# Transposes of the edge-count matrix for blocks 4 to 9 moved from PE and ACT to SP DMA transposes

A Trainium2 kernel in raw Bass, reviewed for correctness before it was run.

## The reference

~~~python
import numpy as np
import jax
import jax.numpy as jnp
def _softmax(x, axis=-1):
    return jax.nn.softmax(x, axis=axis)
def _gelu(x):
    return jax.nn.gelu(x, approximate=True)
def _silu(x):
    return jax.nn.silu(x)
def _sigmoid(x):
    return jax.nn.sigmoid(x)
def _layernorm(x, axis=-1, eps=1e-05):
    m = jnp.mean(x, axis=axis, keepdims=True)
    v = jnp.var(x, axis=axis, keepdims=True)
    return (x - m) / jnp.sqrt(v + eps)
def _scatter_add(tgt, idx, src, axis=0):
    return tgt.at[idx].add(src)
def _segment_sum(src, seg, n):
    return jax.ops.segment_sum(src, seg, n)
kernel_name = 'mk_gnn_ffn_d1_gnn_r8_03ea4a'
def setup_inputs(seed: int=0):
    np.random.seed(seed)
    _w = jnp.asarray
    def _rec_inputs():
        import jax
        import jax.numpy as jnp
        _gk = jax.random.key(seed)
        x = -0.0003019 + 1 * jax.random.normal(jax.random.fold_in(_gk, 1), (1250, 1024), jnp.float32)
        src = jax.random.randint(jax.random.fold_in(_gk, 2), (20000,), 0, 1250, jnp.int32)
        dst = jax.random.randint(jax.random.fold_in(_gk, 3), (20000,), 0, 1250, jnp.int32)
        _o = jnp.argsort(dst, stable=True)
        src = src[_o]
        dst = dst[_o]
        return (x, src, dst)
    x, src, dst = _rec_inputs()
    def _L0_gnn_setup():
        import jax, jax.numpy as jnp
        import numpy as np
        N = 2500
        E = 40000
        D_IN = 1024
        D_OUT = 1024
        key = jax.random.key(seed)
        k1, k2, k3, k4 = jax.random.split(key, 4)
        x = jax.random.normal(k1, (N, D_IN), dtype=jnp.float32)
        edge_index = jax.random.randint(k2, (2, E), 0, N, dtype=jnp.int64)
        W = jax.random.normal(k3, (D_OUT, D_IN), dtype=jnp.float32) * (1.0 / np.sqrt(D_IN))
        b = jax.random.normal(k4, (D_OUT,), dtype=jnp.float32) * 0.01
        return {'x': x, 'edge_index': edge_index, 'W': W, 'b': b}
    _L0_gnn_all = _L0_gnn_setup()
    _L0_gnn_in = {k: v for k, v in _L0_gnn_all.items() if k in ('W', 'b')}
    del _L0_gnn_all
    def _L0_ffn_setup():
        import jax, jax.numpy as jnp
        import numpy as np
        B, S, H = (8, 1024, 1024)
        FF = 512
        E = 8
        TOP_K = 2
        LN_EPS = 1e-12
        def _layernorm(x, w, b):
            mu = jnp.mean(x, axis=-1, keepdims=True)
            var = jnp.mean(jnp.square(x - mu), axis=-1, keepdims=True)
            return (x - mu) * jax.lax.rsqrt(var + LN_EPS) * w + b
        key = jax.random.key(seed)
        ks = jax.random.split(key, 8)
        sc_h = 1.0 / np.sqrt(H)
        sc_ff = 1.0 / np.sqrt(FF)
        return {'hidden_states': jax.random.normal(ks[0], (B, S, H), jnp.float32), 'router_w': jax.random.normal(ks[1], (E, H), jnp.float32) * sc_h, 'router_b': jnp.zeros((E,), jnp.float32), 'w1': jax.random.normal(ks[2], (E, FF, H), jnp.float32) * sc_h, 'b1': jax.random.normal(ks[3], (E, FF), jnp.float32) * 0.01, 'w2': jax.random.normal(ks[4], (E, H, FF), jnp.float32) * sc_ff, 'b2': jax.random.normal(ks[5], (E, H), jnp.float32) * 0.01, 'ln_w': jnp.ones((H,), jnp.float32), 'ln_b': jnp.zeros((H,), jnp.float32)}
    _L0_ffn_all = _L0_ffn_setup()
    _L0_ffn_in = {k: v for k, v in _L0_ffn_all.items() if k in ('router_w', 'router_b', 'w1', 'b1', 'w2', 'b2', 'ln_w', 'ln_b')}
    del _L0_ffn_all
    return {'x': x, 'src': src, 'dst': dst, 'L0_gnn_W': _L0_gnn_in['W'], 'L0_gnn_b': _L0_gnn_in['b'], 'L0_ffn_router_w': _L0_ffn_in['router_w'], 'L0_ffn_router_b': _L0_ffn_in['router_b'], 'L0_ffn_w1': _L0_ffn_in['w1'], 'L0_ffn_b1': _L0_ffn_in['b1'], 'L0_ffn_w2': _L0_ffn_in['w2'], 'L0_ffn_b2': _L0_ffn_in['b2'], 'L0_ffn_ln_w': _L0_ffn_in['ln_w'], 'L0_ffn_ln_b': _L0_ffn_in['ln_b']}
def reference(x, src, dst, L0_gnn_W, L0_gnn_b, L0_ffn_router_w, L0_ffn_router_b, L0_ffn_w1, L0_ffn_b1, L0_ffn_w2, L0_ffn_b2, L0_ffn_ln_w, L0_ffn_ln_b):
    import jax
    import jax.numpy as jnp
    def _L0_gnn_ref(x, edge_index, W, b):
        import jax, jax.numpy as jnp
        import numpy as np
        N = 2500
        E = 40000
        D_IN = 1024
        D_OUT = 1024
        num_nodes = x.shape[0]
        self_idx = jnp.arange(num_nodes, dtype=edge_index.dtype)
        ei = jnp.concatenate([edge_index, jnp.stack([self_idx, self_idx], axis=0)], axis=1)
        row, col = (ei[0], ei[1])
        h = jnp.einsum('nd,od->no', x, W) + b
        deg = jnp.zeros((num_nodes,), dtype=h.dtype).at[row].add(1.0)
        deg_inv_sqrt = deg ** (-0.5)
        norm = deg_inv_sqrt[row] * deg_inv_sqrt[col]
        msg = norm[:, None] * h[col]
        out = jax.ops.segment_sum(msg, row, num_segments=num_nodes)
        return out
    def _L0_ffn_ref(hidden_states, router_w, router_b, w1, b1, w2, b2, ln_w, ln_b):
        import jax, jax.numpy as jnp
        import numpy as np
        B, S, H = (8, 1024, 1024)
        FF = 512
        E = 8
        TOP_K = 2
        LN_EPS = 1e-12
        def _layernorm(x, w, b):
            mu = jnp.mean(x, axis=-1, keepdims=True)
            var = jnp.mean(jnp.square(x - mu), axis=-1, keepdims=True)
            return (x - mu) * jax.lax.rsqrt(var + LN_EPS) * w + b
        b, s, h = hidden_states.shape
        flat = hidden_states.reshape(-1, h)
        logits = flat @ router_w.T + router_b
        topk_vals, topk_idx = jax.lax.top_k(logits, TOP_K)
        topk_w = jax.nn.softmax(topk_vals, axis=-1)
        out = jnp.zeros_like(flat)
        n_exp = w1.shape[0]
        for e in range(n_exp):
            cw = jnp.sum(jnp.where(topk_idx == e, topk_w, 0.0), axis=-1)
            y = jax.nn.gelu(flat @ w1[e].T + b1[e], approximate=False)
            y = y @ w2[e].T + b2[e]
            out = out + y * cw[:, None]
        out = out.reshape(b, s, h) + hidden_states
        return _layernorm(out, ln_w, ln_b)
    edge_index = jnp.stack([src, dst])
    x = x + _L0_gnn_ref(_layernorm(x, axis=-1), edge_index, L0_gnn_W, L0_gnn_b)
    x = x + _L0_ffn_ref(_layernorm(x, axis=-1)[None], L0_ffn_router_w, L0_ffn_router_b, L0_ffn_w1, L0_ffn_b1, L0_ffn_w2, L0_ffn_b2, L0_ffn_ln_w, L0_ffn_ln_b)[0]
    return x
_drawn_inputs = setup_inputs
def setup_inputs(seed=0):
    import zlib
    import numpy as np
    out = dict(_drawn_inputs(seed))
    spreads = {'L0_ffn_router_b': (0.0, 0.1), 'L0_ffn_ln_w': (1.0, 0.2), 'L0_ffn_ln_b': (0.0, 0.1)}
    factors = {'L0_gnn_b': 2.852, 'L0_ffn_b1': 24.252, 'L0_ffn_b2': 8.0}
    for name, (base, spread) in spreads.items():
        noise = np.random.default_rng([zlib.crc32(name.encode()), seed]).standard_normal(out[name].shape)
        drawn = base * np.exp(spread * noise) if base else spread * noise
        out[name] = jnp.asarray(drawn.astype(out[name].dtype))
    for name, factor in factors.items():
        out[name] = (out[name] * factor).astype(out[name].dtype)
    return out
~~~

## The kernel before

This version passed the check below.

Parts that the change does not touch are left out, as marked.

~~~python
from contextlib import ExitStack
import concourse.bass as bass
from concourse import mybir
from concourse.alu_op_type import AluOpType as ALU
F32 = mybir.dt.float32
F16 = mybir.dt.float16
F8 = mybir.dt.float8e4
I32 = mybir.dt.int32
U32 = mybir.dt.uint32
ACT = mybir.ActivationFunctionType
AXX = mybir.AxisListType.X
ds = bass.ds
P = 128
N = 1250
NT = -(-N // P)
NP = NT * P
D = 1024
DK = D // P
HALF = 512
E = 20000
EP = P
ET = -(-E // EP)
BIG = 1000.0
NE = 8
FF = 512
FK = FF // P
PIECES = 8
STAGES = 4
NW = 4 * NT
WD = P // 4
WK = NT * WD
MAIN = 5
RING = 16
EXTRA = 2
ETP = ET + MAIN + EXTRA
NSTEP = -(-(ET - MAIN) // EXTRA)
SPLIT = 4096
WORD = 20
NWORD = NW // WORD
OHW = P + WK
COUNT_GROUPS = (0, 1, 2, 3), (4, 5, 6, 7), (8, 9)
NG = len(COUNT_GROUPS)
PART_1, PART_2 = (0, 1), (2,)
STEP_BLOCKS = (0, 1), (2, 3), (4,), (5,), (6,), (7,), (8,), (9,)
NORM_GROUPS = (0,), (1,), (2, 3, 4, 5), (6, 7, 8, 9)
QUARTERS = 4
AGAIN = 4
WSCALE = 256.0
EPS1 = 1e-5
EPS2 = 1e-12
CT = 3
CH = CT * P
CPE = -(-N // CH)
CAP = CPE * CH
NROW = NP + CH
MAXC = NE + 2 * N // CH + 2
EXACT16 = 2048
RANGE_CONSTS, PE_CONSTS, EDGE_CONSTS, ALL_CONSTS = 4, 7, 8, 15
LAST_GROUPS = (0, 1, 2, 3), (4, 5, 6, 7), (8, 9)
ACT_TILES = (0, 1), (4, 5), (8,)
ADDED = LAST_GROUPS[0]
WHOLE = LAST_GROUPS[1] + LAST_GROUPS[2]
BASE = 336
CPT = CAP // P
BIG_STEPS = (EXACT16 // EP - 1 - MAIN) // EXTRA + 1
assert NWORD * WORD == NW and (MAIN + (BIG_STEPS - 1) * EXTRA) * EP < EXACT16
assert CPE & (CPE - 1) == 0
FIRST = 0, 1
FIRST_CH = len(FIRST) * P
FIRST_TILES = 7
PLAN = 32
EARLY = 4
BY_PE = 2
W2AT = DK * FF
WB = 2 * PIECES * D
LO = PIECES * D
class Steps:
    def __init__(self, eng, sem):
        self.eng, self.sem, self.base, self.k = eng, sem, 0, 0
    def enter(self, base):
        self.base, self.k = base, 0
    def did(self, ins):
        self.k += 1
        ins.then_inc(self.sem, 1)
    def wait(self):
        self.eng.wait_ge(self.sem, self.base + self.k)
    def link(self, ins):
        self.did(ins)
        self.wait()
def build(nc, x, src, dst, dst_rows, wst, b, router_w, router_b, b1, b2, ln_w, ln_b,
          x2_rows, cw_rows, acc_rows, slot_table, out):
    ctx = ExitStack()
    with ctx:
        def sb(name, shape, dt):
            return ctx.enter_context(nc.sbuf_tensor(name, shape, dt))
        def sem(name):
            return ctx.enter_context(nc.semaphore(name))
        rows_and_counts = sb("rows_and_counts", [P, CT * D + NT * NP * 3 // 4], F32)
        early = rows_and_counts[:, 0:CT * D]
        counts = rows_and_counts[:, CT * D:]
# ... lines 101 to 110 left out
        at += D // 2
        raw_lo = early[:, at:at + NP // 2].bitcast(F16)
        assert at + NP // 2 <= CT * D
        ident = sb("ident", [P, P], F32)
        ident16 = sb("ident16", [P, P], F16)
# ... lines 116 to 134 left out
        wbuf1 = wbufs[:, WB:]
        ct_hi = counts[:, 0:NT * NP // 2].bitcast(F16)
        ct_lo = counts[:, NT * NP // 2:].bitcast(F8)
        at = 0
        step_from = counts[:, at:at + NSTEP]
# ... lines 140 to 149 left out
        at += 2 * NW
        bias_row = counts[0:1, 2 * NP:2 * NP + D]
        span_row = counts[:, at:at + 4 * NW]
        steps_f = span_row[:, 3 * NW:4 * NW]
# ... lines 154 to 160 left out
        words_f = counts[:, at:at + NWORD + 1]
        assert at + NWORD + 1 <= NP
        def strip_cols(w):
            at = NT * NP // 2 + w // 4 * (NP // 4) + w % 4 * 2 * MAIN
            return counts[:, at:at + 2 * MAIN]
        work = sb("work", [P, CT * D], F32)
        xn = work[:, 0:D]
# ... lines 168 to 201 left out
        def choice(r):
            return oh_all[:].bitcast(F16)[:, r * 2 * NE:(r + 1) * 2 * NE]
        carry = sb("carry", [P, NE], F32)
        slot_of = sb("slot_of", [P, NE], F32)
# ... lines 206 to 248 left out
        y_lo = counts[:, at:at + FK * CH // 2].bitcast(F16)
        assert at + FK * CH // 2 <= NT * NP * 3 // 4
        y_out = [work[:, i * D:(i + 1) * D] for i in range(CT)]
        b2_row = [wbuf1[:, 2 * PIECES * D + i * 2 * D:2 * PIECES * D + (i + 1) * 2 * D].bitcast(F32) for i in range(2)]
# ... lines 253 to 261 left out
        at = (RING + EXTRA) * OHW
        raw_counts = [wbuf1[:, at + i * 2 * NP:at + (i + 1) * 2 * NP].bitcast(F32) for i in range(2)]
        XT_AT = 2 * (NT - 2) * D
        at += 4 * NP
        raw16 = [wbuf1[:, at + i * NP:at + (i + 1) * NP] for i in range(2)]
        assert at + 2 * NP <= XT_AT
        xt = wbuf1[:, XT_AT:]
        w_hi, w_lo = e_hi[0], e_lo[0]
        hs = wbuf1
        ps = ctx.enter_context(nc.psum_tensor("ps", [P, 8 * HALF], F32))
        def bank(i, n=1):
            return ps[:, i * HALF:(i + n) * HALF]
        count_ps = [bank(0), bank(1)]
        raw_ps = [bank(2)[:, 0:WK], bank(7)[:, 0:WK]]
# ... lines 276 to 278 left out
        deg_lo_ps = misc_ps[:, 48:48 + NT]
        agg_ps = [bank(0, 2), bank(2, 2)]
        x2t_ps = bank(4, 2)
        router_ps = bank(6)
        rank_ps = bank(7)
        up_ps = [ps[:, c * HALF:c * HALF + CH] for c in range(FK)]
        x4_ps = [ps[:, (4 + i) * HALF:(4 + i) * HALF + CH] for i in range(2)]
        down_ps = [bank(6), bank(7)]
        act_step5 = sem("act_step5")
        agg_done = sem("agg_done")
        b_in = sem("b_in")
        bias_hi_done = sem("bias_hi_done")
        bias_in = sem("bias_in")
        bias_lo_done = sem("bias_lo_done")
        blank = sem("blank")
        chunks_done = sem("chunks_done")
        consts_done = sem("consts_done")
        consts_in = sem("consts_in")
        count_done = sem("count_done")
        count_hi_read = sem("count_hi_read")
        cols_done = sem("cols_done")
        lo_read = sem("lo_read")
        lo_turned = sem("lo_turned")
        raw32_done = sem("raw32_done")
        raw_lo_done = sem("raw_lo_done")
        cw_copied = sem("cw_copied")
        cw_done = sem("cw_done")
        cw_in = sem("cw_in")
        cw_stored = sem("cw_stored")
        deg_done = sem("deg_done")
        deg_sqrt = sem("deg_sqrt")
        deg_summed = sem("deg_summed")
        dis_done = sem("dis_done")
        down_done = sem("down_done")
        down_read = sem("down_read")
        dst_rows_in = sem("dst_rows_in")
        dve_step = sem("dve_step")
        dve_step3 = sem("dve_step3")
        dve_step4 = sem("dve_step4")
        dve_step5 = sem("dve_step5")
        e_lo_done = sem("e_lo_done")
        edges_in = sem("edges_in")
        finished = sem("finished")
# ... lines 322 to 343 left out
        raw_done = sem("raw_done")
        raw_read = sem("raw_read")
        ranges2_done = sem("ranges2_done")
        ranges_done = sem("ranges_done")
# ... lines 348 to 408 left out
        def stored(eng, r):
            eng.wait_ge(x2_first_stored, 16 * min(r, FIRST_TILES))
            eng.wait_ge(x2_stored, 16 * r + 16 * max(r - FIRST_TILES, 0))
        def words_of(eng):
            at = 2 * NW
            words = [eng.value_load(ranges[0:1, at + h:at + h + 1], min_val=0, max_val=2 ** WORD - 1) for h in range(NWORD)]
            return words, eng.value_load(ranges[0:1, at + NWORD:at + NWORD + 1], min_val=0, max_val=1)
        def extra_steps(eng, w):
            first = eng.value_load(ranges[0:1, w:w + 1], min_val=0, max_val=ET - 1)
            steps = eng.value_load(ranges[0:1, NW + w:NW + w + 1], min_val=0, max_val=SPLIT ** 2 - 1)
            return first, steps // SPLIT, steps % SPLIT
        block = ctx.enter_context(nc.Block())
        @block.gpsimd
        def _(pool):
# ... lines 423 to 521 left out
            def chunk(c, ahead=None, last=False):
# ... lines 523 to 547 left out
                for i in range(CT):
                    pool.wait_ge(y_ready, CT * c + (i + 1))
                    settle(pool)
                    g.indirect_dma_start(out=acc_rows, out_offset=bass.IndirectOffsetOnAxis(
                        ap=ids_out[:, i:i + 1].bitcast(U32), axis=0), in_=y_out[i], in_offset=None,
                        compute_op=ALU.add).then_inc(added[i], 16)
                    if last and i:
                        pool.wait_ge(added[i - 1], 16 * c + 16)
                        pool.sem_inc(last_adds, 1)
# ... lines 557 to 584 left out
        def _(sp):
# ... lines 586 to 603 left out
            for q in range(PIECES, PIECES + STAGES):
                piece(q, True)
            for dst_ap, src_ap in ((rw[:], router_w), (rb_row[:], router_b.partition_broadcast(P)), (b1t[:], b1),
                                   (lnw_row[:], ln_w.partition_broadcast(P))):
                sp.dma_start(dst_ap, src_ap).then_inc(consts_in, 16)
            sp.wait_ge(table_in, 1)
            slot_table_v = slot_table.rearrange("(e p t) o -> p e (t o)", e=NE, p=P)
            slot_ids_v = slot_ids[:].rearrange("p (e t) -> p e t", e=NE)
            sp.dma_start(slot_table_v, slot_ids_v).then_inc(consts_in, 16)
            sp.wait_ge(spare_in, 1)
            for i in range(CT):
                rows = slice(i * P, (i + 1) * P)
                sp.dma_start(x2_rows[rows, :], zero_row).then_inc(spare_in, 16)
                sp.dma_start(cw_rows[rows, :], zero_row[:, 0:NE]).then_inc(spare_in, 16)
                sp.dma_start(acc_rows[rows, :], zero_row).then_inc(spare_in, 16)
            sp.dma_start(b_row[:], ln_b.partition_broadcast(P)).then_inc(lnb_in, 16)
            for m in range(BY_PE, NT):
                at = m % 2 * 2 * D
                sp.wait_ge(xs_done, m + 1)
                sp.wait_ge(lin_done, m - 1)
                sp.dma_start_transpose(xt[:, at:at + 2 * D].rearrange("p (b k) -> p b k", k=P), xs).then_inc(xt_in, 16)
            sp.wait_ge(hs_lo_done, AGAIN)
            sp.dma_start(t[:, 0:AGAIN * D].rearrange("p (r d) -> p r d", d=D),
                         x[0:AGAIN * P, :].rearrange("(r p) d -> p r d", p=P)).then_inc(x_again0, 16)
            sp.wait_ge(hs_lo_done, NT)
            sp.dma_start(t[:, AGAIN * D:].rearrange("p (r d) -> p r d", d=D),
                         x[AGAIN * P:, :].rearrange("(r p) d -> p r d", p=P)).then_inc(x_again1, 16)
            for r in range(NT):
                rows = slice(CH + r * P, CH + (r + 1) * P)
                sp.wait_ge(xn_done, NT + r + 1)
                sp.dma_start(acc_rows[rows, :], xn).then_inc(x2_stored, 16)
                sp.wait_ge(xs_done, NT + r + 1)
                sp.dma_start(x2_rows[rows, :], xs.bitcast(F32)).then_inc(x2_first_stored if r < FIRST_TILES else x2_stored, 16)
                if r == FIRST_TILES + 1:
                    sp.wait_ge(scattered_first, 16 * 2 * FIRST_TILES)
                    sp.dma_start(ids_first[:], slot_table_v[:, 0, 0:len(FIRST)]).then_inc(ids_in, 16)
                if 2 <= r:
                    piece(PIECES + STAGES + r - 2, True)
            sp.wait_ge(cw_done, 1)
            sp.dma_start(cw_rows[CH:, :].rearrange("(r p) e -> p r e", p=P),
                         cw[:].rearrange("p (r e) -> p r e", e=NE)).then_inc(cw_stored, 16)
            sp.wait_ge(scattered, 16 * 2 * (NT - FIRST_TILES))
            sp.dma_start(ids[:], slot_table_v[:, 0, 0:CT]).then_inc(ids_in, 16)
# ... lines 647 to 658 left out
            for r in range(NT):
                sp.wait_ge(last_adds, sp.value_load(needs[0:1, r:r + 1], min_val=1, max_val=CT + 1))
                settle(sp)
                sp.dma_start(fin[r], acc_rows[CH + r * P:CH + (r + 1) * P, :]).then_inc(fin_in[r], 16)
            for n, r in enumerate(WHOLE):
                sp.wait_ge(finished, n + 1)
                sp.dma_start(out[r * P:(r + 1) * P, :], fin[r]).then_inc(out_stored, 16)
            sp.wait_ge(out_stored, 16 * NT)
        @block.scalar
        def _(act):
# ... lines 669 to 683 left out
            def norm_std(n):
                cs = slice(NORM_GROUPS[n][0], NORM_GROUPS[n][-1] + 1)
                act.wait_ge(var_done, n + 1)
                a.activation(std5[:, cs], var5[:, cs], ACT.Sqrt).then_inc(std_done, 1)
            def xs_hi(m):
                act.wait_ge(xn_done, m + 1)
                if m:
                    act.wait_ge(xt_done, min(m, BY_PE))
                if m > BY_PE:
                    act.wait_ge(xt_in, 16 * (m - BY_PE))
                a.activation(xs[:, 0:D], xn, ACT.Copy).then_inc(xs_hi_done, 1)
            def raw_out(w):
                m, j = w // 4, w % 4
                raw32, hi = [r[m % 2].rearrange("p (h d) -> p h d", d=P)[:, :, j * WD:(j + 1) * WD]
                             for r in (raw_counts, raw16)]
                strip = raw_ps[w % 2].rearrange("p (h d) -> p h d", d=WD)
                act.wait_ge(raw_done, w + 1)
                with act.If(big):
                    if m >= 2:
                        act.wait_ge(raw_lo_done, m - 1)
                    a.activation(raw32, strip, ACT.Copy).then_inc(raw32_done, 1)
                a.activation(hi, strip, ACT.Copy).then_inc(raw_read, 1)
            def count_hi(m, groups):
                for g in groups:
                    his = COUNT_GROUPS[g]
                    q, at = NG * m + g, m * NP + his[0] * P
                    act.wait_ge(count_done, q + 1)
                    a.activation(ct_hi[:, at:at + len(his) * P], count_ps[q % 2][:, 0:len(his) * P], ACT.Copy
                                 ).then_inc(count_hi_read, 1)
            def xt_hi(m):
                if m >= BY_PE:
                    return
                act.wait_ge(xt_done, m + 1)
                a.activation(xt[:, m % 2 * 2 * D:m % 2 * 2 * D + D], xt_ps, ACT.Copy).then_inc(xt_hi_done, 1)
            def h_out(m, lin_ps=lin_ps):
                act.wait_ge(lin_done, m + 1)
                a.activation(t[:, m * D:(m + 1) * D], lin_ps, ACT.Copy, scale=1.0 / WSCALE).then_inc(lin_read, 1)
            act.wait_ge(consts_done, RANGE_CONSTS + 1)
            a.activation(hold[:, 1:2], span[:, 7:8], ACT.Sqrt)
            act.wait_ge(b_in, 16)
            a.activation(bias2[0:1, :], bias_row, ACT.Copy, scale=WSCALE).then_inc(bias_hi_done, 1)
            weight_hi(0)
            norm_std(0)
            weight_hi(1)
            xs_hi(0)
# ... lines 729 to 738 left out
            norms = 2
            for m, blocks in enumerate(STEP_BLOCKS):
                windows = [4 * k + j for k in blocks for j in range(4)]
                if m:
                    h_out(m - 1)
                raw_out(windows[0])
                if norms < len(NORM_GROUPS) and m + 1 == NORM_GROUPS[norms][0]:
                    norm_std(norms)
                    norms += 1
                xs_hi(m + 1)
                if m:
                    raw_out(windows[1])
                    count_hi(blocks[0] - 1, PART_1)
                else:
                    weight_hi(6)
# ... lines 754 to 756 left out
                if m:
                    count_hi(blocks[0] - 1, PART_2)
                xt_hi(m + 1)
                for w in windows[3:6]:
                    raw_out(w)
                if len(blocks) == 2:
                    count_hi(blocks[0], PART_1)
                    raw_out(windows[6])
                    count_hi(blocks[0], PART_2)
                    raw_out(windows[7])
            h_out(NT - 3)
# ... lines 768 to 830 left out
            def chunk(c, e, split, first=False, last=False):
                if split is not None and not first:
                    for j in range(EARLY):
                        piece_hi(e, j, split)
# ... lines 835 to 839 left out
                if last:
                    return
                for j in range(DK):
                    turned(c + 1, j)
                    if split is not None and 2 <= j < 2 + PIECES - EARLY:
                        piece_hi(e, EARLY + j - 2, split)
            def next_bias(e, h, c0):
# ... lines 847 to 849 left out
            def expert(e, h, split):
                plan = act.value_load(plans[0:1, ds(e, 1)], min_val=0, max_val=PLAN ** 2 * 4 - 1)
                c0, c1 = plan // (4 * PLAN), plan // 4 % PLAN
                act.wait_ge(down_done, c0 * (2 * CT) + 1)
                if isinstance(e, int) and e == NE - 1:
                    settle(act)
                    c_last = act.value_load(last_chunk[:], min_val=NE - 1, max_val=MAXC - 3)
# ... lines 857 to 890 left out
            sums_of(0)
            for n, tiles in enumerate(LAST_GROUPS):
                cs = slice(tiles[0], tiles[-1] + 1)
                act.wait_ge(var5_done, n + 1)
# ... lines 895 to 904 left out
        def _(dve):
# ... lines 906 to 1057 left out
            def count_lo(m):
                with dve.If(big):
                    dve.wait_ge(spare_in, 1)
                    dve.wait_ge(raw_read, 4 * m + 4)
                    dve.wait_ge(raw32_done, 4 * m + 4)
                    v.tensor_tensor(raw_lo, raw_counts[m % 2], raw16[m % 2], ALU.subtract).then_inc(raw_lo_done, 1)
                    for g, his in enumerate(COUNT_GROUPS):
                        n, cs = len(his) * P, slice(m * NP + his[0] * P, m * NP + (his[-1] + 1) * P)
                        dve.wait_ge(lo_turned, NG * m + g + 1)
                        v.tensor_tensor(ct_lo[:, cs], count_ps[0][:, 0:n], zero_row[:, 0:n],
                                        ALU.subtract, saturate=False).then_inc(lo_read, 1)
# ... lines 1069 to 1260 left out
            st3.link(v.tensor_tensor(chunk_f[:], chunk_f[:], chunk_i[:], ALU.add))
            v.tensor_scalar(chunk_at[:], chunk_f[:], float(NE * CPE - 1), None, ALU.min).then_inc(chunks_done, 1)
            first_turned(3)
            dve.wait_ge(ranges2_done, 1)
# ... lines 1265 to 1303 left out
            def chunk(c, e, h, split, first=False, last=False):
                st4.enter(c * LINKS4)
                if split is not None and not first:
                    for j in range(EARLY):
                        piece_lo(e, j, split)
# ... lines 1309 to 1320 left out
                for i in range(CT):
                    for n in range(2):
# ... lines 1323 to 1332 left out
                        if not last:
                            turned(c + 1, k + 2)
                        if split is not None and 1 <= k <= PIECES - EARLY:
                            piece_lo(e, EARLY + k - 1, split)
                if last:
                    return
                dve.wait_ge(y_ready, c * CT + CT)
                v.tensor_copy(hold[:, 1:2], hold[:, 0:1]).then_inc(y_ready_b2, 1)
                if split is not None and not first:
                    add_lnb(e)
                    for r, at in ((0, 1), (NT - 3, NE - 2)):
                        if isinstance(e, int) and e == at:
                            add_lnb(r)
            LINKS4 = FK
            def expert(e, h, pair, split):
                plan = dve.value_load(plans[0:1, ds(e, 1)], min_val=0, max_val=PLAN ** 2 * 4 - 1)
                c0, c1 = plan // (4 * PLAN), plan // 4 % PLAN
                dve.wait_ge(b2_in[h], pair * 16 + 16)
                if isinstance(e, int) and e == NE - 1:
                    settle(dve)
                    c_last = dve.value_load(last_chunk[:], min_val=NE - 1, max_val=MAXC - 3)
# ... lines 1354 to 1382 left out
            def weigh(r):
                by_act = any(r in pair for pair in ACT_TILES)
                mean, centre = (minus5[:, r:r + 1], ALU.add) if by_act else (mv5[:, r, 0:1], ALU.subtract)
                v.scalar_tensor_tensor(fin[r], fin[r], mean, lnw_row[:], centre, ALU.mult).then_inc(weighed, 1)
            for n, tiles in enumerate(LAST_GROUPS):
                own = tiles
                if n < len(ACT_TILES):
# ... lines 1390 to 1423 left out
        def _(pe):
            mm = nc.tensor.matmul
            pe.wait_ge(consts_done, PE_CONSTS)
            pe.wait_ge(spans_cols, 1)
            for i, vv in enumerate((first_v, last_v)):
                for h in range(2):
                    ins = nc.tensor.transpose(misc_ps[:, (2 * i + h) * P:(2 * i + h + 1) * P], vv[:, h, :], ident[:])
# ... lines 1431 to 1436 left out
            def transposed(out, rows):
                for j in range(DK):
                    for h in range(2):
                        ins = mm(out[:, j * P:(j + 1) * P], rows[:, h * D + j * P:h * D + (j + 1) * P], ident16[:],
                                 start=(h == 0), stop=(h == 1), skip_group_check=True)
                return ins
            def turn(m):
                if m >= BY_PE:
                    return
                pe.wait_ge(xs_done, m + 1)
                if m:
                    pe.wait_ge(xt_lo_done, m)
                transposed(xt_ps, xs).then_inc(xt_done, 1)
            def count_window(w):
                m, j = w // 4, w % 4
                o = raw_ps[w % 2]
                if w >= 2:
                    pe.wait_ge(raw_read, w - 1)
                for u in range(MAIN):
                    n = w * MAIN + u
                    at = n % RING * OHW
                    pe.wait_ge(onehot_done, n + 1)
                    mm(o, onehots[:, at:at + P], onehots[:, at + P:at + OHW], start=(u == 0), stop=False,
                       skip_group_check=True).then_inc(onehot_used, 1)
                with pe.If(extras[w // WORD] // 2 ** (w % WORD) % 2):
                    _, s0, s1 = extra_steps(pe, w)
                    with pe.Fori(s0, s1) as i:
                        for u in range(EXTRA):
                            at = (RING + u) * OHW
                            pe.wait_ge(extra_done, i * EXTRA + (u + 1))
                            mm(o, onehots[:, at:at + P], onehots[:, at + P:at + OHW], start=False, stop=False,
                               skip_group_check=True).then_inc(extra_used, 1)
                mm(o[:, m * WD:(m + 1) * WD], ident16[:], ident16[:, j * WD:(j + 1) * WD], start=False, stop=False,
                   skip_group_check=True)
                mm(o[:, 0:1], zeros16, zeros16[:, 0:1], start=False, stop=True, skip_group_check=True).then_inc(raw_done, 1)
            def count_turn(m, groups):
                pe.wait_ge(raw_read, 4 * m + 4)
                for g in groups:
                    his, q = COUNT_GROUPS[g], NG * m + g
                    if q >= 2:
                        pe.wait_ge(count_hi_read, q - 1)
                    for i, hi in enumerate(his):
                        ins = mm(count_ps[q % 2][:, i * P:(i + 1) * P], raw16[m % 2][:, hi * P:(hi + 1) * P], ident16[:],
                                 start=True, stop=True)
                    ins.then_inc(count_done, 1)
            def count_turn_lo(m):
                with pe.If(big):
                    pe.wait_ge(raw_lo_done, m + 1)
                    pe.wait_ge(count_hi_read, NG * (m + 1))
                    for g, his in enumerate(COUNT_GROUPS):
                        if m + g:
                            pe.wait_ge(lo_read, NG * m + g)
                        for i, hi in enumerate(his):
                            ins = mm(count_ps[0][:, i * P:(i + 1) * P], raw_lo[:, hi * P:(hi + 1) * P], ident16[:],
                                     start=True, stop=True)
                        ins.then_inc(lo_turned, 1)
                    pe.wait_ge(lo_read, NG * (m + 1))
            def linear(m, quarter, out=lin_ps):
                if quarter == 0:
                    pe.wait_ge(xt_lo_done, min(m + 1, BY_PE))
                    if m >= BY_PE:
                        pe.wait_ge(xt_in, 16 * (m - BY_PE) + 16)
                    if m and out is lin_ps:
                        pe.wait_ge(lin_read, m)
                per = 2 * DK // QUARTERS
                for part in range(quarter * per, (quarter + 1) * per):
                    n, k = part // DK, part % DK
                    if m == 0 and n == 0:
                        pe.wait_ge(w_lo_done, k + 1)
                    at = m % 2 * 2 * D + k * P
# ... lines 1507 to 1512 left out
                    if k == DK - 1:
                        if m == 0 and n == 0:
                            pe.wait_ge(bias_in, 16)
                        ins = mm(o, ones16[0:2, :], bias2[0:2, n * HALF:(n + 1) * HALF], start=False, stop=True)
# ... lines 1517 to 1521 left out
            extras, big = words_of(pe)
            for m, blocks in enumerate(STEP_BLOCKS):
                windows = [4 * k + j for k in blocks for j in range(4)]
                count_window(windows[0])
                linear(m, 0)
                count_window(windows[1])
                if m:
                    count_turn(blocks[0] - 1, PART_1)
                linear(m, 1)
                count_window(windows[2])
                if m:
                    count_turn(blocks[0] - 1, PART_2)
                    count_turn_lo(blocks[0] - 1)
                turn(m + 1)
                if len(blocks) == 2:
                    count_window(windows[3])
                linear(m, 2)
                if len(blocks) == 2:
                    count_window(windows[4])
                    count_window(windows[5])
                    count_turn(blocks[0], PART_1)
                    count_window(windows[6])
                    count_turn(blocks[0], PART_2)
                    count_turn_lo(blocks[0])
                count_window(windows[-1])
                linear(m, 3)
            linear(NT - 2, 0)
            count_turn(NT - 1, PART_1)
            linear(NT - 2, 1)
            count_turn(NT - 1, PART_2)
            count_turn_lo(NT - 1)
            turn(NT - 1)
            pe.wait_ge(count_hi_read, NG * NT)
            for r in range(NT):
                for m in range(NT):
                    cs = slice(m * NP + r * P, m * NP + (r + 1) * P)
                    mm(misc_ps[:, r:r + 1], ct_hi[:, cs], ones16[:, 0:1], start=(m == 0), stop=(m == NT - 1),
                       skip_group_check=True)
            mm(deg_lo_ps, zeros16[:], zeros16[:, 0:NT], start=True, stop=False, skip_group_check=True)
            with pe.If(big):
                for r in range(NT):
                    for m in range(NT):
                        cs = slice(m * NP + r * P, m * NP + (r + 1) * P)
                        mm(deg_lo_ps[:, r:r + 1], ct_lo[:, cs], ones16[:, 0:1], start=False, stop=False,
                           skip_group_check=True)
            mm(deg_lo_ps, zeros16[:], zeros16[:, 0:NT], start=False, stop=True, skip_group_check=True).then_inc(deg_done, 1)
            linear(NT - 2, 2)
            linear(NT - 2, 3)
            for quarter in range(QUARTERS):
                linear(NT - 1, quarter, xt_ps)
            def aggregate(r, n):
                o = agg_ps[r % 2][:, n * HALF:(n + 1) * HALF]
                if r >= 2:
                    pe.wait_ge(var_done, len(NORM_GROUPS) + r - 1)
                for m in range(NT):
                    cs = slice(m * NP + r * P, m * NP + (r + 1) * P)
                    at = m * 2 * D + n * HALF
                    if r == 0:
                        pe.wait_ge(hs_lo_done, m + 1)
                    mm(o, ct_hi[:, cs], hs[:, at:at + HALF], start=(m == 0), stop=False, skip_group_check=True)
                    mm(o, ct_hi[:, cs], hs[:, D + at:D + at + HALF], start=False, stop=False, skip_group_check=True)
                with pe.If(big):
                    for m in range(NT):
                        cs = slice(m * NP + r * P, m * NP + (r + 1) * P)
                        at = m * 2 * D + n * HALF
                        mm(o, ct_lo[:, cs], hs[:, at:at + HALF], start=False, stop=False, skip_group_check=True)
# ... lines 1588 to 1605 left out
                pe.wait_ge(mask_done, 2 * r + 2)
                pe.wait_ge(slots_done, r)
                first, second = choice(r)[:, 0:NE], choice(r)[:, NE:2 * NE]
                mm(rank_ps[:, 0:NE], tri16[:], first, start=True, stop=False)
                mm(rank_ps[:, 0:NE], tri16[:], second, start=False, stop=True)
                mm(rank_ps[:, NE:2 * NE], ones16[:], first, start=True, stop=False)
                ins = mm(rank_ps[:, NE:2 * NE], ones16[:], second, start=False, stop=True)
                if r == NT - 1:
                    v = N - r * P
                    mm(rank_ps[:, 2 * NE:3 * NE], ones16[0:v, :], first[0:v, :], start=True, stop=False)
                    ins = mm(rank_ps[:, 2 * NE:3 * NE], ones16[0:v, :], second[0:v, :], start=False, stop=True)
                ins.then_inc(rank_done, 1)
            def turn_first(j, tiles):
                for i in tiles:
                    if j == 0:
                        pe.wait_ge(gathered[i], 16)
                    for h in range(2):
                        ins = mm(x4_ps[j % 2][:, i * P:(i + 1) * P],
                                 gx0[i].bitcast(F16)[:, h * D + j * P:h * D + (j + 1) * P],
                                 ident16[:], start=(h == 0), stop=(h == 1), skip_group_check=True)
                return ins
            pe.wait_ge(count_hi_read, NG * NT)
            for r in range(NT + 2):
                if r < NT:
                    aggregate(r, 0)
                if r >= 2:
                    route(r - 2)
                if r < NT:
                    aggregate(r, 1)
                if 1 <= r <= NT:
                    turn2(r - 1)
                if r == NT + 1:
                    for j in range(2):
                        turn_first(j, FIRST).then_inc(first_done, 1)
                if r >= 2:
                    rank(r - 2)
            pe.sem_inc(down_done, 1)
            def turn4(c, j):
                pe.wait_ge(x4_lo_done, c * DK + (j + 1))
                for i in range(CT):
                    if j == 0:
                        pe.wait_ge(gathered[i], c * 16 + 16)
                    for h in range(2):
# ... lines 1649 to 1652 left out
            def up(c, w, wide=CH, first=0):
                together = 3 if first else 2
                for js in [(j,) for j in range(DK - together)] + [tuple(range(DK - together, DK))]:
                    for j in js:
                        pe.wait_ge(x4_lo_done, c * DK + (j + 3))
                        if first and j + 2 < DK:
                            turn_first(j + 2, range(len(FIRST), CT)).then_inc(x4_done, 1)
                    for f in range(FK):
# ... lines 1661 to 1669 left out
            def down(c, w, last=False):
# ... lines 1671 to 1674 left out
                for i in range(CT):
                    for n in range(2):
# ... lines 1677 to 1687 left out
                        if not last:
                            if k == 2:
                                following = entry_of(c + 1)
                            turn4(c + 1, k + 2)
                return following
            def half_of(c):
                return pe.value_load(chunk_at[0:1, ds(c, 1)], min_val=0, max_val=NE * CPE - 1) // CPE % 2 * WB
            def entry_of(c):
                e = pe.value_load(chunk_at[0:1, ds(c, 1)], min_val=0, max_val=NE * CPE - 1) // CPE
                plan = pe.value_load(plans[0:1, ds(e, 1)], min_val=0, max_val=PLAN ** 2 * 4 - 1)
                need = pe.value_load(chunk_ups[0:1, ds(c, 1)], min_val=FK, max_val=NE * PIECES)
                return e, plan, need
            def weights_ready(table, c):
                need = pe.value_load(table[0:1, ds(c, 1)], min_val=FK, max_val=NE * PIECES)
# ... lines 1702 to 1734 left out
def kernel(x, src, dst, L0_gnn_W, L0_gnn_b, L0_ffn_router_w, L0_ffn_router_b, L0_ffn_w1, L0_ffn_b1, L0_ffn_w2,
# ... lines 1736 to 1739 left out
    x = np.asarray(x)
    xp = np.zeros((NP, D), np.float32)
    xp[:N] = x
    src, dst = np.asarray(src), np.asarray(dst)
    def edge_tiles(a, behind):
        rows = np.full((ET * EP,), behind, a.dtype)
        rows[:E] = a
        return rows.reshape(ET, EP)
    wst = np.zeros((NE + 1, PIECES, P, D), np.float32)
    wst[0] = np.asarray(L0_gnn_W).T.reshape(PIECES, P, D)
# ... lines 1750 to 1768 left out
    args = {k: nc.dram_tensor(k + "_in", a.shape, mybir.dt.from_np(a.dtype), kind="ExternalInput").ap()
            for k, a in arrays.items()}
    y = nc.dram_tensor("out_dram", (NP, D), F32, kind="ExternalOutput").ap()
    scratch = {
        "x2_rows": nc.dram_tensor("x2_rows", (NROW, D), F32).ap(),
        "cw_rows": nc.dram_tensor("cw_rows", (NROW, NE), F32).ap(),
        "acc_rows": nc.dram_tensor("acc_rows", (NROW, D), F32).ap(),
        "slot_table": nc.dram_tensor("slot_table", (NE * CAP, 1), I32).ap(),
    }
    build(nc, **args, **scratch, out=y)
    r = run_bass_kernel_spmd(nc, [{k + "_in": a for k, a in arrays.items()}], core_ids=[0])
    return r.results[0]["out_dram"][:N]
~~~

## The change

The normalised aggregation needs each 128-row block of the fp16 edge-count matrix transposed into `ct_hi`. Until now PE multiplied each block by an identity and ACT copied the result out of PSUM. This version keeps that path for the first `COUNTS_BY_PE` = 4 blocks and sends blocks 4 to 9 through SP's DMA transpose, straight from `raw16` to `ct_hi`. It takes work off PE and ACT in the window loop, with a new semaphore `ct_in` guarding reuse of the two `raw16` buffers and the first use of `ct_hi`.

~~~diff
--- before.py
+++ after.py
@@ -70,8 +70,9 @@
 FIRST_TILES = 7
 PLAN = 32
 EARLY = 4
 BY_PE = 2
+COUNTS_BY_PE = 4
 W2AT = DK * FF
 WB = 2 * PIECES * D
 LO = PIECES * D
 class Steps:
@@ -296,8 +297,9 @@
         consts_in = sem("consts_in")
         count_done = sem("count_done")
         count_hi_read = sem("count_hi_read")
         cols_done = sem("cols_done")
+        ct_in = sem("ct_in")
         lo_read = sem("lo_read")
         lo_turned = sem("lo_turned")
         raw32_done = sem("raw32_done")
         raw_lo_done = sem("raw_lo_done")
@@ -621,8 +623,14 @@
                 at = m % 2 * 2 * D
                 sp.wait_ge(xs_done, m + 1)
                 sp.wait_ge(lin_done, m - 1)
                 sp.dma_start_transpose(xt[:, at:at + 2 * D].rearrange("p (b k) -> p b k", k=P), xs).then_inc(xt_in, 16)
+                for n, blocks in enumerate(STEP_BLOCKS):
+                    if n == m - 1 and blocks[0] >= COUNTS_BY_PE:
+                        k = blocks[0]
+                        sp.wait_ge(raw_read, 4 * k + 4)
+                        sp.dma_start_transpose(ct_hi[:, k * NP:(k + 1) * NP].rearrange("p (h d) -> p h d", d=P),
+                                               raw16[k % 2]).then_inc(ct_in, 16)
             sp.wait_ge(hs_lo_done, AGAIN)
             sp.dma_start(t[:, 0:AGAIN * D].rearrange("p (r d) -> p r d", d=D),
                          x[0:AGAIN * P, :].rearrange("(r p) d -> p r d", p=P)).then_inc(x_again0, 16)
             sp.wait_ge(hs_lo_done, NT)
@@ -701,10 +709,14 @@
                 with act.If(big):
                     if m >= 2:
                         act.wait_ge(raw_lo_done, m - 1)
                     a.activation(raw32, strip, ACT.Copy).then_inc(raw32_done, 1)
+                if j == 0 and m >= COUNTS_BY_PE + 2:
+                    act.wait_ge(ct_in, 16 * (m - 1 - COUNTS_BY_PE))
                 a.activation(hi, strip, ACT.Copy).then_inc(raw_read, 1)
             def count_hi(m, groups):
+                if m >= COUNTS_BY_PE:
+                    return
                 for g in groups:
                     his = COUNT_GROUPS[g]
                     q, at = NG * m + g, m * NP + his[0] * P
                     act.wait_ge(count_done, q + 1)
@@ -1469,8 +1481,10 @@
                 mm(o[:, m * WD:(m + 1) * WD], ident16[:], ident16[:, j * WD:(j + 1) * WD], start=False, stop=False,
                    skip_group_check=True)
                 mm(o[:, 0:1], zeros16, zeros16[:, 0:1], start=False, stop=True, skip_group_check=True).then_inc(raw_done, 1)
             def count_turn(m, groups):
+                if m >= COUNTS_BY_PE:
+                    return
                 pe.wait_ge(raw_read, 4 * m + 4)
                 for g in groups:
                     his, q = COUNT_GROUPS[g], NG * m + g
                     if q >= 2:
@@ -1481,9 +1495,9 @@
                     ins.then_inc(count_done, 1)
             def count_turn_lo(m):
                 with pe.If(big):
                     pe.wait_ge(raw_lo_done, m + 1)
-                    pe.wait_ge(count_hi_read, NG * (m + 1))
+                    pe.wait_ge(count_hi_read, NG * min(m + 1, COUNTS_BY_PE))
                     for g, his in enumerate(COUNT_GROUPS):
                         if m + g:
                             pe.wait_ge(lo_read, NG * m + g)
                         for i, hi in enumerate(his):
@@ -1550,9 +1564,10 @@
             linear(NT - 2, 1)
             count_turn(NT - 1, PART_2)
             count_turn_lo(NT - 1)
             turn(NT - 1)
-            pe.wait_ge(count_hi_read, NG * NT)
+            pe.wait_ge(count_hi_read, NG * COUNTS_BY_PE)
+            pe.wait_ge(ct_in, 16 * (NT - COUNTS_BY_PE))
             for r in range(NT):
                 for m in range(NT):
                     cs = slice(m * NP + r * P, m * NP + (r + 1) * P)
                     mm(misc_ps[:, r:r + 1], ct_hi[:, cs], ones16[:, 0:1], start=(m == 0), stop=(m == NT - 1),
@@ -1623,9 +1638,10 @@
                         ins = mm(x4_ps[j % 2][:, i * P:(i + 1) * P],
                                  gx0[i].bitcast(F16)[:, h * D + j * P:h * D + (j + 1) * P],
                                  ident16[:], start=(h == 0), stop=(h == 1), skip_group_check=True)
                 return ins
-            pe.wait_ge(count_hi_read, NG * NT)
+            pe.wait_ge(count_hi_read, NG * COUNTS_BY_PE)
+            pe.wait_ge(ct_in, 16 * (NT - COUNTS_BY_PE))
             for r in range(NT + 2):
                 if r < NT:
                     aggregate(r, 0)
                 if r >= 2:
~~~

## The check

The check is the build for the chip, then a run in the instruction-level simulator with its race detector on. The run must end, and the outputs must be finite and agree with the reference within bounds. The ways it can end:

A. it passes
B. a data race: two accesses to the same memory (SBUF, PSUM or DRAM) that nothing orders, a PSUM bank conflict among them
C. a semaphore race: a wait that different increments can meet, or an increment or clear that is not ordered with a wait and can change what the wait sees
D. deadlock or hang: instructions wait on each other for ever, whether the build finds the cycle, the simulator stops, or the run times out
E. NaN or inf turns up in an output or on the way
F. wrong values: finite, but they differ from the reference by more than the check allows
G. a read of memory that was never written or still holds another tile's data, or an access out of bounds
H. the build refuses the kernel: no space, an operand or instruction that the hardware rules do not allow, or a check of the builder such as low-precision accumulation
I. the chip stops the program with an error

## The review, before the run

**Transpose layout.** The old path gave `ct_hi[i, m*NP+hi*P+j] = raw16[j, hi*P+i]`. The new destination view, `"p (h d) -> p h d"` with d=P, has the form already used for `xt`, so the blocks land alike. Both sides are fp16, with 128 rows and 1280 columns. Offsets within the tensors are multiples of 32 bytes: 2560·k in `ct_hi`, and 26368 plus 2560·i in `wbuf1`. All these transposes are issued from SP, so there is one transposing stream.

**Counts.** `n == m - 1` selects k=4 at m=3 up to k=9 at m=8. That is six DMAs and 96 increments, which matches `16 * (NT - COUNTS_BY_PE)`. `count_hi_read` ends at 12, and the visible PE waits were lowered to 12. `count_turn_lo` uses `min(m + 1, COUNTS_BY_PE)`.

**Deadlock.** SP issues the `xt` transpose for m before it waits on `raw_read` for block m+1. That block is counted in PE step m-1, which needs only earlier `xt` transposes. Block 6's wait needs the DMA of block 4, issued after `raw_read` 20. No cycle found.

**`ct_hi` aliases.** `bias_row` covers words 2560 to 3584, which are blocks 4 and part of 5. SP has waited for `lin_done` ≥ 2 by then, and PE's `linear(0)` waits for `bias_in`. The visible range scratch is asserted below NP words, inside blocks 0 and 1.

**PSUM.** `count_turn` no longer waits for `raw_read` 40. The PE wait for `ct_in` 96 replaces it, because SP waited for `raw_read` 40 before the last DMA. This covers banks 2 and 7 before the degree and aggregation matmuls. ACT's reads of banks 0 and 1 are covered by `count_hi_read` 12.

**`hs` over `raw16`.** `hs` is scaled after the degrees, and PE forms the degrees only after `ct_in` 96. All six DMAs must be complete for that total, so it is sound.

**`raw16` reuse and the intermediate `ct_in` waits.** This deserves the least trust. ACT overwrites `raw16[m % 2]` after `act.wait_ge(ct_in, 16 * (m - 1 - COUNTS_BY_PE))`: 16 at block 6, 32 at block 7, then 48 and 64. Each wait is meant to name one DMA, that of block m-2. It does so only if the DMA of block m-1 cannot add to `ct_in` first.

- The DMA of block 5 is issued after `xs_done` ≥ 5, `lin_done` ≥ 3 and `raw_read` ≥ 24. `xs_done` leads back to `xt_in` 32, which is an `xt` transpose issued before the DMA of block 4. Block 5's `raw_out` has no `ct_in` wait, since 5 < 6.
- Nothing therefore waits for block 4's DMA before block 5's is issued.
- ACT reaches its wait for 16 just after `raw_read` becomes 24, so block 5's DMA may be in flight too. Sixteen may come from block 4, from block 5, or from parts of both. The same holds for 32 with blocks 5 and 6, and so on.

The Trainium skill's page "DMA: Bandwidth & Descriptors" says that completion is not FIFO per issuing engine, and that two in-flight DMAs sharing a semaphore can satisfy a wait meant for one of them. One queue is no substitute for a wait.

The older `xt_in` does not have this defect. `xs_hi` waits for `16 * (m - BY_PE)` before it rewrites `xs`, so each transpose is issued only after the previous one has landed. The kernel also separates `x_again0` from `x_again1`, and uses lists such as `gathered[i]`, `added[i]` and `fin_in[r]`.

In likely timing, block 4's DMA finishes a whole step earlier, so values would be right. A detector working on ordering should still object to the semaphore. If it models one queue's increments as ordered, the version passes.

**Numerics.** The DMA moves the same fp16 bits that the identity matmul reproduced. No change.

Chances: A 0.27, B 0.06, C 0.56, D 0.04, E 0.01, F 0.02, G 0.01, H 0.02, I 0.01.

Forecast: C

## The result

The version failed with a semaphore race.

~~~text
SemaphoreRace: Activation (I-2116) waits for semaphore $113 ct_in >= 16, which can be met by SP (I-1549) (incremented it to 16) and also by SP (I-1554) (incremented it to 32): on hardware the wait may pass after either.
~~~

## The repair

A later version passed the same check. Against the failing version:

~~~diff
--- before.py
+++ after.py
@@ -292,19 +292,19 @@
         bias_in = sem("bias_in")
         bias_lo_done = sem("bias_lo_done")
         blank = sem("blank")
         chunks_done = sem("chunks_done")
         consts_done = sem("consts_done")
         consts_in = sem("consts_in")
         count_done = sem("count_done")
         count_hi_read = sem("count_hi_read")
         cols_done = sem("cols_done")
-        ct_in = sem("ct_in")
+        ct_in = [sem(f"ct_in{i}") for i in range(2)]
         lo_read = sem("lo_read")
         lo_turned = sem("lo_turned")
         raw32_done = sem("raw32_done")
         raw_lo_done = sem("raw_lo_done")
         cw_copied = sem("cw_copied")
         cw_done = sem("cw_done")
         cw_in = sem("cw_in")
         cw_stored = sem("cw_stored")
         deg_done = sem("deg_done")
@@ -623,19 +623,19 @@
                 at = m % 2 * 2 * D
                 sp.wait_ge(xs_done, m + 1)
                 sp.wait_ge(lin_done, m - 1)
                 sp.dma_start_transpose(xt[:, at:at + 2 * D].rearrange("p (b k) -> p b k", k=P), xs).then_inc(xt_in, 16)
                 for n, blocks in enumerate(STEP_BLOCKS):
                     if n == m - 1 and blocks[0] >= COUNTS_BY_PE:
                         k = blocks[0]
                         sp.wait_ge(raw_read, 4 * k + 4)
                         sp.dma_start_transpose(ct_hi[:, k * NP:(k + 1) * NP].rearrange("p (h d) -> p h d", d=P),
-                                               raw16[k % 2]).then_inc(ct_in, 16)
+                                               raw16[k % 2]).then_inc(ct_in[k % 2], 16)
             sp.wait_ge(hs_lo_done, AGAIN)
             sp.dma_start(t[:, 0:AGAIN * D].rearrange("p (r d) -> p r d", d=D),
                          x[0:AGAIN * P, :].rearrange("(r p) d -> p r d", p=P)).then_inc(x_again0, 16)
             sp.wait_ge(hs_lo_done, NT)
             sp.dma_start(t[:, AGAIN * D:].rearrange("p (r d) -> p r d", d=D),
                          x[AGAIN * P:, :].rearrange("(r p) d -> p r d", p=P)).then_inc(x_again1, 16)
             for r in range(NT):
                 rows = slice(CH + r * P, CH + (r + 1) * P)
                 sp.wait_ge(xn_done, NT + r + 1)
@@ -705,19 +705,19 @@
                 raw32, hi = [r[m % 2].rearrange("p (h d) -> p h d", d=P)[:, :, j * WD:(j + 1) * WD]
                              for r in (raw_counts, raw16)]
                 strip = raw_ps[w % 2].rearrange("p (h d) -> p h d", d=WD)
                 act.wait_ge(raw_done, w + 1)
                 with act.If(big):
                     if m >= 2:
                         act.wait_ge(raw_lo_done, m - 1)
                     a.activation(raw32, strip, ACT.Copy).then_inc(raw32_done, 1)
                 if j == 0 and m >= COUNTS_BY_PE + 2:
-                    act.wait_ge(ct_in, 16 * (m - 1 - COUNTS_BY_PE))
+                    act.wait_ge(ct_in[m % 2], 16 * ((m - COUNTS_BY_PE) // 2))
                 a.activation(hi, strip, ACT.Copy).then_inc(raw_read, 1)
             def count_hi(m, groups):
                 if m >= COUNTS_BY_PE:
                     return
                 for g in groups:
                     his = COUNT_GROUPS[g]
                     q, at = NG * m + g, m * NP + his[0] * P
                     act.wait_ge(count_done, q + 1)
                     a.activation(ct_hi[:, at:at + len(his) * P], count_ps[q % 2][:, 0:len(his) * P], ACT.Copy
@@ -1560,19 +1560,20 @@
                 count_window(windows[-1])
                 linear(m, 3)
             linear(NT - 2, 0)
             count_turn(NT - 1, PART_1)
             linear(NT - 2, 1)
             count_turn(NT - 1, PART_2)
             count_turn_lo(NT - 1)
             turn(NT - 1)
             pe.wait_ge(count_hi_read, NG * COUNTS_BY_PE)
-            pe.wait_ge(ct_in, 16 * (NT - COUNTS_BY_PE))
+            for i in range(2):
+                pe.wait_ge(ct_in[i], 16 * (NT - COUNTS_BY_PE) // 2)
             for r in range(NT):
                 for m in range(NT):
                     cs = slice(m * NP + r * P, m * NP + (r + 1) * P)
                     mm(misc_ps[:, r:r + 1], ct_hi[:, cs], ones16[:, 0:1], start=(m == 0), stop=(m == NT - 1),
                        skip_group_check=True)
             mm(deg_lo_ps, zeros16[:], zeros16[:, 0:NT], start=True, stop=False, skip_group_check=True)
             with pe.If(big):
                 for r in range(NT):
                     for m in range(NT):
@@ -1634,19 +1635,20 @@
                 for i in tiles:
                     if j == 0:
                         pe.wait_ge(gathered[i], 16)
                     for h in range(2):
                         ins = mm(x4_ps[j % 2][:, i * P:(i + 1) * P],
                                  gx0[i].bitcast(F16)[:, h * D + j * P:h * D + (j + 1) * P],
                                  ident16[:], start=(h == 0), stop=(h == 1), skip_group_check=True)
                 return ins
             pe.wait_ge(count_hi_read, NG * COUNTS_BY_PE)
-            pe.wait_ge(ct_in, 16 * (NT - COUNTS_BY_PE))
+            for i in range(2):
+                pe.wait_ge(ct_in[i], 16 * (NT - COUNTS_BY_PE) // 2)
             for r in range(NT + 2):
                 if r < NT:
                     aggregate(r, 0)
                 if r >= 2:
                     route(r - 2)
                 if r < NT:
                     aggregate(r, 1)
                 if 1 <= r <= NT:
                     turn2(r - 1)
~~~

## Why

**The fault.** Six DMA transposes on SP all increment the single semaphore `ct_in` by 16. ACT then uses intermediate totals of it to mean one particular DMA: `act.wait_ge(ct_in, 16 * (m - 1 - COUNTS_BY_PE))`.

`raw16` has two buffers, chosen by `m % 2`. Before ACT writes the first window of block 6 into `raw16[0]`, the DMA of block 4 must have finished reading it. For m = 6 the wait is 16 * (6 - 1 - 4) = 16. It is the only ACT wait on `ct_in` with that value, so it is the one in the message.

**Counting out the SP side.** `n == m - 1` selects block 4 (index 2 of `STEP_BLOCKS`) at m = 3 and block 5 at m = 4. Their increments take `ct_in` to 16 and to 32, as the message says of I-1549 and I-1554. From one to the next the code shows five SP instructions: two waits, the `xt` transpose, the `raw_read` wait and the `ct_hi` transpose. The two numbers differ by five.

**Why both can meet the wait.** Block 5's DMA is issued once SP has passed `xs_done` >= 5, `lin_done` >= 3 and `raw_read` >= 24. None of these requires block 4's DMA to be complete. The `xt_in` total of 32 behind `xs_done` ends with the `xt` transpose of m = 3, which SP issues before block 4's DMA.

The write that takes `raw_read` to 24 belongs to window 23. It comes before window 24 in ACT's code, so SP can issue block 5's DMA before ACT passes its wait for 16. Both DMAs can then be in flight on one semaphore, and 16 need not mean block 4.

The ACT waits for 32, 48 and 64 have the same shape. The message names only the one for 16.

**The repair.** Three changed places do the work:
- `ct_in = [sem(f"ct_in{i}") for i in range(2)]` gives each `raw16` buffer its own semaphore.
- `.then_inc(ct_in[k % 2], 16)` sends blocks 4, 6, 8 to the first and 5, 7, 9 to the second.
- `act.wait_ge(ct_in[m % 2], 16 * ((m - COUNTS_BY_PE) // 2))` asks for 16, 16, 32, 32 at blocks 6, 7, 8, 9.

On one semaphore the DMAs now follow one another. Block 6's DMA needs `raw_read` >= 28, which ACT reaches only after writing block 6. That comes after ACT's wait for block 4 on the same semaphore. Blocks 8, 7 and 9 follow in the same way.

Every intermediate total therefore has one possible source. This is a real ordering, so the repair cures the fault and does not merely hide it from the check.

The two PE loops, `pe.wait_ge(ct_in[i], 16 * (NT - COUNTS_BY_PE) // 2)`, only follow the split: three DMAs per semaphore give 48 each. The old PE wait for 96 was the full total and could be met only by all six.

**Not settled.** The run does not show whether values were ever wrong, since the message is about what may satisfy the wait. It also does not show whether the later ACT waits would each have been reported.

## On a chip

It could do harm on a chip: ACT could overwrite `raw16[0]` with block 6 while part of block 4's transpose is still reading it, leaving wrong counts in `ct_hi`. This rests on the Trainium skill's page "DMA: Bandwidth & Descriptors", which says that a DMA's increments come separately from its engines, and that a shared semaphore let a wait pass early on trn2 in another program. How many engines these transposes use and how often the window would be hit is not shown, and in ACT's code about a whole step of work lies between the write that releases block 4's DMA and the wait for 16.

## The review in hindsight

The forecast C was right, and the review named the exact wait, value and pair of blocks. The deciding step was "Nothing therefore waits for block 4's DMA before block 5's is issued." It came from listing the conditions for issuing block 5's DMA and following `xs_done` back to an `xt` transpose issued before block 4's DMA.

The comparison with `xt_in` helped too. There each transpose must land before `xs` is rewritten, so the shared counter is sound.

The review left 0.27 on a pass, in case the detector took increments from one queue as ordered. The message shows that it does not.

One phrase was loose: ACT reaches the wait "just after `raw_read` becomes 24". In code order `h_out` and the `raw_done` >= 25 wait come between. That gives SP more time to issue block 5's DMA and block 4's DMA more time to land, but it orders neither, so the conclusion stands.

## What to carry to other kernels

When several DMAs increment one semaphore, a wait for a partial total shows that the DMAs counted in it are done only if no further DMA on that semaphore can be issued before they are known to be complete. List what each issue waits for, and check that the earlier completion is among them or follows from them; being on the same queue alone does not count. For buffers in rotation, consider one semaphore per buffer, and check that reuse of the buffer makes each of its DMAs wait for the one before. A wait for the full total of all increments does not raise this question, since it needs every one of them.
